# A change to a kernel

A Trainium2 kernel in raw Bass. Each change is traced through the code before it is run; then its result is given, and at the end why.

## The inputs

From the reference program:

~~~python
kernel_name = 'mk_xattn_ffn_d1_seqx_r8_8c0a59'
~~~

The reference program's inputs, by name, type and shape:

~~~text
x: float32 [32, 64, 128]
ctx_1024: float32 [32, 64, 128]
L0_xattn_Wq: float32 [128, 128]
L0_ffn_gate_W: float32 [128, 8]
L0_ffn_W1: float32 [8, 128, 256]
L0_ffn_b1: float32 [8, 256]
L0_ffn_W2: float32 [8, 256, 128]
L0_ffn_b2: float32 [8, 128]
~~~

## The kernel

This version passes the check below.

~~~python
import concourse.bass as bass
from concourse import mybir
from contextlib import ExitStack
fp32 = mybir.dt.float32
fp16 = mybir.dt.float16
i32 = mybir.dt.int32
ALU = mybir.AluOpType
ACT = mybir.ActivationFunctionType
AX = mybir.AxisListType
class Chain:
    def __init__(self, engine, semaphore, base=0):
        self.engine, self.semaphore, self.base, self.count = engine, semaphore, base, 0
    def mark(self, instruction):
        instruction.then_inc(self.semaphore, 1)
        self.count += 1
    def wait(self):
        self.engine.wait_ge(self.semaphore, self.base + self.count)
    def link(self, instruction, meanwhile=None):
        self.mark(instruction)
        if meanwhile:
            meanwhile()
        self.wait()
def xattn_moe(nc, x, ctx, wq, gate_w, w1, b1, w2, b2, out):
    P = 128
    BATCH, SEQ, D = x.shape
    E, _, HID = w1.shape
    TOKENS = BATCH * SEQ
    TILES = TOKENS // P
    TG = 4
    GROUPS = TILES // TG
    GT = TG * P
    C = HID // P
    EPS = 1e-5
    SCALE = float(D) ** -0.5
    MASKED = 1e30
    SX, SW, SH = 16.0, 64.0, 16.0
    FULL = (0, 3)
    FULL_LAST = (0, 7)
    HB = 2 * C
    Y_FREE = 2
    WARM_UP = 9
    PAIRS = E // 2
    NB2 = 3 * 32
    x_v = x.rearrange("b s d -> (b s) d").rearrange("(t p) d -> p t d", p=P)
    ctx_v = ctx.rearrange("b s d -> (b s) d").rearrange("(t p) d -> p t d", p=P)
    out_v = out.rearrange("b s d -> (b s) d").rearrange("(t p) d -> p t d", p=P)
    w1_v = w1.rearrange("e d h -> d e h")
    w2_v = w2.rearrange("e (c p) n -> p (e c) n", p=P)
    def is_split(g, e):
        return e not in (FULL_LAST if isinstance(g, int) and g == GROUPS - 1 else FULL)
    def splits(g, e):
        return g * (E - len(FULL)) + sum(is_split(g, i) for i in range(e + 1))
    stack = ExitStack()
    with stack:
        def sb(name, shape, dt=fp32):
            return stack.enter_context(nc.sbuf_tensor(name, shape, dt))
        def bank(name):
            return stack.enter_context(nc.psum_tensor(name, [P, 512], fp32))
        def sem(name):
            return stack.enter_context(nc.semaphore(name))
        x_sb = sb("x_sb", [P, TILES, D])
        ctx_sb = sb("ctx_sb", [P, TILES, D])
        wq_sb = sb("wq_sb", [P, D])
        gate_sb = sb("gate_sb", [P, E])
        b1_rows = sb("b1_rows", [E * C, P])
        b2_rows = sb("b2_rows", [NB2, D])
        w1_sb = sb("w1_sb", [P, E, HID])
        w2_sb = sb("w2_sb", [P, E, C, D])
        ident = sb("ident", [P, P])
        ident16 = sb("ident16", [P, P], fp16)
        mask = sb("mask", [P, P])
        restart = sb("restart", [P, TG, E])
        half = sb("half", [P, TILES])
        warm = sb("warm", [P, 4 * P], fp16)
        wq_stats = sb("wq_stats", [P, 6])
        wq_mv = sb("wq_mv", [P, 2])
        wq_c = sb("wq_c", [P, D])
        gram = sb("gram", [P, D])
        wqT = sb("wqT", [P, D])
        b1T = sb("b1T", [P, 2, E * C])
        w1_hi = sb("w1_hi", [P, E, HID], fp16)
        w1_lo = sb("w1_lo", [P, E, HID], fp16)
        w2_hi = sb("w2_hi", [P, E, C, D], fp16)
        w2_lo = sb("w2_lo", [P, E, C, D], fp16)
        gate_hi = sb("gate_hi", [P, E], fp16)
        gate_lo = sb("gate_lo", [P, E], fp16)
        b2_cat = sb("b2_cat", [NB2, D], fp16)
        stats = sb("stats", [P, TILES, 6])
        mv = sb("mv", [P, TILES, 2])
        rstd = sb("rstd", [P, TILES])
        xT = sb("xT", [P, TG, P])
        ctxT = sb("ctxT", [P, TG, P])
        keysT = sb("keysT", [P, TG, P])
        values = sb("values", [P, TG, D])
        neg_s = sb("neg_s", [P, TG, P])
        neg_max = sb("neg_max", [P, TG])
        probs = sb("probs", [P, TG, P])
        row_sum = sb("row_sum", [P, TG])
        inv_sum = sb("inv_sum", [P, TG])
        probsT = sb("probsT", [P, TG, P])
        x1 = sb("x1", [P, TG, D])
        stats2 = sb("stats2", [P, TG, 6])
        mv2 = sb("mv2", [P, TG, 2])
        var2 = sb("var2", [P, TG])
        rstd2 = sb("rstd2", [P, TG])
        xf = sb("xf", [P, TG, D])
        logits = sb("logits", [P, TG, E])
        top8 = sb("top8", [P, TG, 8])
        below = sb("below", [P, TG, E])
        gate_exp = sb("gate_exp", [P, TG, E])
        is_second = sb("is_second", [P, TG, E])
        nth = sb("nth", [P, TG, E])
        one_above = sb("one_above", [P, TG])
        above = sb("above", [P, TG, E])
        chosen = sb("chosen", [P, TG, E])
        sum_two = sb("sum_two", [P, TG])
        sum_all = sb("sum_all", [P, TG])
        inv_two = sb("inv_two", [P, TG])
        weight = sb("weight", [P, TG, E])
        weight_y = sb("weight_y", [P, 2, TG, E])
        weight_cat = sb("weight_cat", [P, TG, NB2], fp16)
        weight_catT = sb("weight_catT", [NB2, TG, P], fp16)
        x_hi = sb("x_hi", [P, GROUPS, GT], fp16)
        x_lo = sb("x_lo", [P, GROUPS, GT], fp16)
        h = sb("h", [P, HB, GT])
        h_hi = sb("h_hi", [P, HB, GT], fp16)
        h_lo = sb("h_lo", [P, HB, GT], fp16)
        acc = sb("acc", [P, TILES, D])
        psA, psB, psC, psD = (bank(f"ps{c}") for c in "ABCD")
        psH = [bank(f"psH{i}") for i in range(2)]
        psY = [bank(f"psY{i}") for i in range(2)]
        LOOP_BANKS = {"xT": psA, "ctxT": psB, "keysT": psC, "values": psB, "scores": psA, "probsT": psB, "attn": psA,
                      "xfT": psB}
        HEAD_BANKS = [{"ctxT": p, "xT": q, "keysT": r, "values": p, "scores": q, "probsT": r, "attn": s, "xfT": s}
                      for p, q, r, s in ((psH[0], psH[1], psC, psD), (psY[0], psY[1], psA, psB))]
        FIRST_BANKS = dict(LOOP_BANKS, ctxT=psC, keysT=psY[1], values=psC)
        LAST_BANKS = (psY[1], psA, psB, psC)
        ALL = range(TG)
        HALVES = list(zip((range(0, 2), range(2, 4)), HEAD_BANKS))
        def n_is_last(g, e):
            return isinstance(g, int) and g * E + e == GROUPS * E - 1
        wq_in, small_in = sem("wq_in"), sem("small_in")
        x_in, ctx_in = [sem("x_in0"), sem("x_in1"), sem("x_in_rest")], [sem("ctx_in0"), sem("ctx_in1"), sem("ctx_in_rest")]
        w1_in = [sem(f"w1_in{p}") for p in range(PAIRS)]
        w2_in = [sem(f"w2_in{p}") for p in range(PAIRS)]
        out_done = sem("out_done")
        warm_zero = sem("warm_zero")
        const_zero, const_ready = sem("const_zero"), sem("const_ready")
        prep_ps, gram_ps, gram_ready, wqT_ready = sem("prep_ps"), sem("gram_ps"), sem("gram_ready"), sem("wqT_ready")
        wq_c_ready, b1_ps = sem("wq_c_ready"), sem("b1_ps")
        b1_ready, small_hi, small_lo = sem("b1_ready"), sem("small_hi"), sem("small_lo")
        w1hi_ready, w1lo_ready = [sem(f"w1hi_ready{p}") for p in range(PAIRS)], sem("w1lo_ready")
        w2hi_ready, w2lo_ready = [sem(f"w2hi_ready{p}") for p in range(PAIRS)], sem("w2lo_ready")
        var_ready, rstd_ready = sem("var_ready"), sem("rstd_ready")
        xT_ps, xT_ready, ctxT_ps, ctxT_ready = sem("xT_ps"), sem("xT_ready"), sem("ctxT_ps"), sem("ctxT_ready")
        keysT_ps, keysT_ready, values_ps, values_ready = (
            sem("keysT_ps"), sem("keysT_ready"), sem("values_ps"), sem("values_ready"))
        scores_ps, neg_ready = sem("scores_ps"), sem("neg_ready")
        probs_ready, probsT_ps, probsT_ready = sem("probs_ready"), sem("probsT_ps"), sem("probsT_ready")
        attn_ps = sem("attn_ps")
        x1_ready, var2_ready, rstd2_ready = sem("x1_ready"), sem("var2_ready"), sem("rstd2_ready")
        xf_ready, xfT_ps, xhi_ready, xlo_ready = sem("xf_ready"), sem("xfT_ps"), sem("xhi_ready"), sem("xlo_ready")
        base_ready = sem("base_ready")
        logits_ps, below_ready, gate_exp_ready = sem("logits_ps"), sem("below_ready"), sem("gate_exp_ready")
        cat_ready, catT_ps, catT_ready, b2_ps, b2_added = (
            sem("cat_ready"), sem("catT_ps"), sem("catT_ready"), sem("b2_ps"), sem("b2_added"))
        z_ps, h_ready, hlo0_ready, hlo_ready = sem("z_ps"), sem("h_ready"), sem("hlo0_ready"), sem("hlo_ready")
        y_ps, y_used = sem("y_ps"), sem("y_used")
        dve_chain = sem("dve_chain")
        block = stack.enter_context(nc.Block())
        def tiles(t):
            return t[:, :].rearrange("p (t n) -> p t n", n=P)
        SLOTS = 2 * E
        CAT_T, B2_PRODUCT, B2_ADD = 3, 4, 5
        X_T, KEYS, VALUES, SCORES, PROBS_T, ATTN, XF_T, LOGITS = 11, 12, 13, 14, 17, 19, 23, 26
        X_OUT, KEYS_OUT, VALUES_OUT, EXPS, PROBS_OUT, X_HI, GATE_EXP = 11, 12, 13, 15, 17, 23, 26
        STATS, MAX, RESIDUAL, NORM2, X_LO, GATE_TOP, CHOICE, WEIGHTS = 8, 14, 19, 20, 23, 26, 28, 29
        FIRST_RSTD, RSTD, BASE = 9, 19, 23
        def run(steps, slot):
            for at, first, step in steps:
                for a in range(first, GROUPS):
                    if max(0, (a - 2) * SLOTS + at) == slot:
                        step(a)
        def banks_of(a):
            return FIRST_BANKS if a == 1 else LOOP_BANKS
        def over(ap, n):
            return ap.unsqueeze(2).broadcast_to([P, TG, n])
        @block.sync
        def _(sp):
            sp.dma_start(x_sb[:, 0:TG, :], x_v[:, 0:TG, :]).then_inc(x_in[0], 16)
            sp.dma_start(ctx_sb[:, 0:TG, :], ctx_v[:, 0:TG, :]).then_inc(ctx_in[0], 16)
            def weights(p):
                e = slice(2 * p, 2 * p + 2)
                sp.dma_start(w1_sb[:, e, :], w1_v[:, e, :]).then_inc(w1_in[p], 16)
                sp.dma_start(w2_sb[:, e, :, :].rearrange("p e c n -> p (e c) n"),
                             w2_v[:, 2 * p * C:(2 * p + 2) * C, :]).then_inc(w2_in[p], 16)
            weights(0)
            sp.dma_start(x_sb[:, TG:2 * TG, :], x_v[:, TG:2 * TG, :]).then_inc(x_in[1], 16)
            sp.dma_start(ctx_sb[:, TG:2 * TG, :], ctx_v[:, TG:2 * TG, :]).then_inc(ctx_in[1], 16)
            sp.dma_start(gate_sb[:, :], gate_w).then_inc(small_in, 16)
            sp.dma_start(b1_rows[:, :], b1.rearrange("e (c p) -> (e c) p", p=P)).then_inc(small_in, 16)
            for q in range(3):
                sp.dma_start(b2_rows[32 * q:32 * q + E, :], b2).then_inc(small_in, 16)
            weights(1)
            for p in range(2, PAIRS):
                weights(p)
            sp.dma_start(x_sb[:, 2 * TG:, :], x_v[:, 2 * TG:, :]).then_inc(x_in[2], 16)
            sp.dma_start(ctx_sb[:, 2 * TG:, :], ctx_v[:, 2 * TG:, :]).then_inc(ctx_in[2], 16)
            def store(g):
                sp.wait_ge(y_used, Y_FREE + (g + 1) * E)
                sp.dma_start(out_v[:, bass.ts(g, TG), :], acc[:, bass.ts(g, TG), :]).then_inc(out_done, 16)
            for g in range(0, GROUPS - 1):
                store(g)
            for t in range(0, TG, 2):
                i = (GROUPS - 1) * TG + t
                sp.wait_ge(y_used, Y_FREE + GROUPS * E - 1 + t + 2)
                sp.dma_start(out_v[:, i:i + 2, :], acc[:, i:i + 2, :]).then_inc(out_done, 16)
            sp.wait_ge(out_done, 16 * (GROUPS - 1 + TG // 2))
        @block.tensor
        def _(pe):
            def transposes(bank, src, ts, ready, wait=lambda t: None):
                for t in ts:
                    wait(t)
                    nc.tensor.transpose(tiles(bank)[:, t, :], src[:, t, :], ident[:, :]).then_inc(ready, 1)
            def x_transposes(a, ts, banks):
                transposes(banks["xT"], x_sb[:, bass.ts(a, TG), :], ts, xT_ps)
            def ctx_transposes(a, ts, banks):
                transposes(banks["ctxT"], ctx_sb[:, bass.ts(a, TG), :], ts, ctxT_ps)
            def key_product(a, ts, banks):
                pe.wait_ge(ctxT_ready, a * TG + ts[-1] + 1)
                cols = slice(ts[0] * P, (ts[-1] + 1) * P)
                nc.tensor.matmul(banks["keysT"][:, cols], gram[:, :], ctxT[:, ts[0]:ts[-1] + 1, :], start=True,
                                 stop=True).then_inc(keysT_ps, len(ts))
            def value_product(a, ts, banks):
                pe.wait_ge(ctxT_ready, a * TG + ts[-1] + 1)
                for t in ts:
                    nc.tensor.matmul(tiles(banks["values"])[:, t, :], ctxT[:, t, :], wqT[:, :], start=True,
                                     stop=True).then_inc(values_ps, 1)
            def score_product(a, ts, banks):
                pe.wait_ge(keysT_ready, a * TG + ts[-1] + 1)
                pe.wait_ge(xT_ready, a * TG + ts[-1] + 1)
                for t in ts:
                    nc.tensor.matmul(tiles(banks["scores"])[:, t, :], xT[:, t, :], keysT[:, t, :], start=True,
                                     stop=True).then_inc(scores_ps, 1)
            def probs_transposes(a, ts, banks):
                transposes(banks["probsT"], probs, ts, probsT_ps, lambda t: pe.wait_ge(probs_ready, a * TG + t + 1))
            def attention_product(a, ts, banks):
                pe.wait_ge(probsT_ready, a * TG + ts[-1] + 1)
                pe.wait_ge(values_ready, a * TG + ts[-1] + 1)
                for t in ts:
                    nc.tensor.matmul(tiles(banks["attn"])[:, t, :], probsT[:, t, :], values[:, t, :], start=True,
                                     stop=True).then_inc(attn_ps, 1)
            def xf_transposes(a, ts, banks):
                transposes(banks["xfT"], xf, ts, xfT_ps, lambda t: pe.wait_ge(xf_ready, a * TG + t + 1))
            def logit_product(a):
                pe.wait_ge(xlo_ready, (a + 1) * TG)
                for t in range(TG):
                    o = psC[:, t * E:(t + 1) * E]
                    hi, lo = (v[:, a, t * P:(t + 1) * P] for v in (x_hi, x_lo))
                    nc.tensor.matmul(o, hi, gate_hi[:, :], start=True, stop=False)
                    nc.tensor.matmul(o, hi, gate_lo[:, :], start=False, stop=False)
                    last = nc.tensor.matmul(o, lo, gate_hi[:, :], start=False, stop=True)
                last.then_inc(logits_ps, 1)
            cat_ps = psD[0:NB2, 0:TG * P // 2].bitcast(fp16).rearrange("p (t n) -> p t n", n=P)
            def cat_transposes(g):
                pe.wait_ge(cat_ready, g + 1)
                for t in range(TG):
                    last = nc.tensor.transpose(cat_ps[:, t, :], weight_cat[:, t, :], ident16[:, :])
                last.then_inc(catT_ps, 1)
            def b2_product(g):
                pe.wait_ge(catT_ready, g + 1)
                for t in range(TG):
                    last = nc.tensor.matmul(tiles(psD)[:, t, :], weight_catT[:, t, :], b2_cat[:, :],
                                            start=True, stop=True)
                last.then_inc(b2_ps, 1)
            def hidden_product(g, e):
                u = (g * E + e) * C
                if e == 0:
                    pe.wait_ge(xhi_ready, (g + 1) * TG)
                pe.wait_ge(w1lo_ready, e // 2 + 1)
                for c in range(C):
                    pe.wait_ge(h_ready, u + c - 1)
                    w = slice(c * P, (c + 1) * P)
                    nc.tensor.matmul(psH[c][:, :], w1_hi[:, e, w], x_hi[:, g, :], start=True, stop=False)
                    nc.tensor.matmul(psH[c][:, :], w1_lo[:, e, w], x_hi[:, g, :], start=False, stop=False)
                    if e == 0 and c == 0:
                        pe.wait_ge(xlo_ready, (g + 1) * TG)
                    nc.tensor.matmul(psH[c][:, :], w1_hi[:, e, w], x_lo[:, g, :], start=False,
                                     stop=True).then_inc(z_ps, 1)
            def output_product(g, e):
                n = g * E + e
                i = e % 2
                split = is_split(g, e)
                if split:
                    pe.wait_ge(w2lo_ready, e // 2 + 1)
                else:
                    pe.wait_ge(w2_in[e // 2], 16)
                pe.wait_ge(h_ready, (n + 1) * C)
                pe.wait_ge(y_used, n + 1)
                last_expert = n_is_last(g, e)
                def add_product(t, hidden, weights, start, stop):
                    o = LAST_BANKS[t][:, 0:D] if last_expert else tiles(psY[i])[:, t, :]
                    for c in range(C):
                        last = nc.tensor.matmul(o, hidden[:, C * i + c, t * P:(t + 1) * P], weights[:, e, c, :],
                                                start=start and c == 0, stop=stop and c == C - 1)
                    if stop and (last_expert or t == TG - 1):
                        last.then_inc(y_ps, 1)
                for t in range(TG):
                    if split:
                        add_product(t, h_hi, w2_hi, last_expert or t == 0, False)
                        add_product(t, h_hi, w2_lo, False, False)
                    else:
                        add_product(t, h, w2_sb, True, True)
                if split:
                    pe.wait_ge(hlo_ready, splits(g, e))
                    pe.wait_ge(hlo0_ready, splits(g, e))
                    for t in range(TG):
                        add_product(t, h_lo, w2_hi, False, last_expert or t == TG - 1)
            def key_step(a):
                pe.wait_ge(below_ready, a)
                key_product(a, ALL, LOOP_BANKS)
            def probs_step(a):
                pe.wait_ge(values_ready, (a + 1) * TG)
                probs_transposes(a, ALL, LOOP_BANKS)
            def inputs_step(a):
                pe.wait_ge(ctx_in[2], 16)
                pe.wait_ge(x_in[2], 16)
                ctx_transposes(a, ALL, LOOP_BANKS)
                x_transposes(a, ALL, LOOP_BANKS)
            steps = [(X_T, 2, inputs_step), (KEYS, 2, key_step), (VALUES, 2, lambda a: value_product(a, ALL, LOOP_BANKS)),
                     (SCORES, 2, lambda a: score_product(a, ALL, LOOP_BANKS)), (PROBS_T, 1, probs_step),
                     (ATTN, 1, lambda a: attention_product(a, ALL, LOOP_BANKS)),
                     (XF_T, 1, lambda a: xf_transposes(a, ALL, LOOP_BANKS)), (LOGITS, 1, logit_product)]
            group_steps = {CAT_T: cat_transposes, B2_PRODUCT: b2_product}
            def after(g, slot):
                run(steps, g * SLOTS + slot)
                if slot in group_steps:
                    group_steps[slot](g)
            def group(g):
                for e in range(E):
                    if e < E - 1:
                        hidden_product(g, e + 1)
                    elif g + 1 < GROUPS:
                        hidden_product(g + 1, 0)
                    after(g, 2 * e)
                    output_product(g, e)
                    after(g, 2 * e + 1)
            pe.wait_ge(warm_zero, 1)
            for _ in range(WARM_UP):
                nc.tensor.matmul(psA[:, :], warm[:, 0:P], warm[:, :], start=True, stop=True)
            pe.wait_ge(const_ready, 1)
            pe.wait_ge(wq_in, 16)
            nc.tensor.transpose(psB[:, 0:P], wq_sb[:, :], ident[:, :]).then_inc(prep_ps, 1)
            pe.wait_ge(x_in[0], 16)
            for ts, banks in HALVES:
                x_transposes(0, ts, banks)
            pe.wait_ge(wq_c_ready, 1)
            nc.tensor.matmul(psD[:, 0:D], wq_sb[:, :], wq_c[:, :], start=True, stop=True).then_inc(gram_ps, 1)
            pe.wait_ge(ctx_in[0], 16)
            for ts, banks in HALVES:
                ctx_transposes(0, ts, banks)
            pe.wait_ge(gram_ready, 1)
            pe.wait_ge(wqT_ready, 1)
            for ts, banks in HALVES:
                key_product(0, ts, banks)
                value_product(0, ts, banks)
            for ts, banks in HALVES:
                score_product(0, ts, banks)
            for ts, banks in HALVES:
                probs_transposes(0, ts, banks)
            for ts, banks in HALVES:
                attention_product(0, ts, banks)
            pe.wait_ge(small_in, 16 * 5)
            nc.tensor.transpose(psY[0][:, 0:E * C], b1_rows[:, :], ident[0:E * C, 0:E * C]).then_inc(b1_ps, 1)
            pe.wait_ge(x_in[1], 16)
            x_transposes(1, ALL, FIRST_BANKS)
            pe.wait_ge(ctx_in[1], 16)
            ctx_transposes(1, ALL, FIRST_BANKS)
            key_product(1, ALL, FIRST_BANKS)
            value_product(1, ALL, FIRST_BANKS)
            for ts, banks in HALVES:
                xf_transposes(0, ts, banks)
            score_product(1, ALL, FIRST_BANKS)
            pe.wait_ge(w1lo_ready, 1)
            for ts, banks in HALVES:
                pe.wait_ge(xlo_ready, ts[-1] + 1)
                tok = slice(ts[0] * P, (ts[-1] + 1) * P)
                for c in range(C):
                    w = slice(c * P, (c + 1) * P)
                    nc.tensor.matmul(psH[c][:, tok], w1_hi[:, 0, w], x_hi[:, 0, tok], start=True, stop=False)
                    nc.tensor.matmul(psH[c][:, tok], w1_hi[:, 0, w], x_lo[:, 0, tok], start=False, stop=False)
                    last = nc.tensor.matmul(psH[c][:, tok], w1_lo[:, 0, w], x_hi[:, 0, tok], start=False, stop=True)
                    if ts[-1] == TG - 1:
                        last.then_inc(z_ps, 1)
            pe.wait_ge(small_lo, 1)
            pe.wait_ge(values_ready, 2 * TG)
            logit_product(0)
            for g in range(GROUPS):
                group(g)
        @block.scalar
        def _(act):
            def copy(dst, src, ready, scale=1.0):
                nc.scalar.activation(dst, src, ACT.Copy, scale=scale).then_inc(ready, 1)
            def evacuate(dst, bank, ps, ready, scale=1.0):
                def step(a, ts, banks):
                    act.wait_ge(ps, a * TG + ts[-1] + 1)
                    v = slice(ts[0], ts[-1] + 1)
                    nc.scalar.activation(dst[:, v, :], tiles(banks[bank])[:, v, :], ACT.Copy,
                                         scale=scale).then_inc(ready, len(ts))
                return step
            x_out = evacuate(xT, "xT", xT_ps, xT_ready)
            ctx_out = evacuate(ctxT, "ctxT", ctxT_ps, ctxT_ready)
            keys_out = evacuate(keysT, "keysT", keysT_ps, keysT_ready)
            values_out = evacuate(values, "values", values_ps, values_ready)
            probs_out = evacuate(probsT, "probsT", probsT_ps, probsT_ready)
            def softmax(a, ts, banks):
                for t in ts:
                    act.wait_ge(neg_ready, a * TG + t + 1)
                    nc.scalar.activation(probs[:, t, :], neg_s[:, t, :], ACT.Exp, bias=neg_max[:, t:t + 1],
                                         scale=-1.0, accum_out=row_sum[:, t:t + 1]).then_inc(probs_ready, 1)
            def x_hi_part(a, ts, banks):
                act.wait_ge(xfT_ps, a * TG + ts[-1] + 1)
                cols = slice(ts[0] * P, (ts[-1] + 1) * P)
                nc.scalar.activation(x_hi[:, a, cols], banks["xfT"][:, cols], ACT.Copy,
                                     scale=SX).then_inc(xhi_ready, len(ts))
            def gate_exps(a):
                act.wait_ge(below_ready, a + 1)
                nc.scalar.activation(gate_exp[:, :, :], below[:, :, :], ACT.Exp).then_inc(gate_exp_ready, 1)
            cat_ps = psD[0:NB2, 0:TG * P // 2].bitcast(fp16).rearrange("p (t n) -> p t n", n=P)
            def cat_out(g):
                act.wait_ge(catT_ps, g + 1)
                copy(weight_catT[:, :, :], cat_ps, catT_ready)
            def hidden_relu(g, e):
                n = g * E + e
                for c in range(C):
                    act.wait_ge(z_ps, n * C + c + 1)
                    scale = SH / (SX * SW) if is_split(g, e) else 1.0
                    bias = b1T[:, int(is_split(g, e)), e * C + c:e * C + c + 1]
                    if is_split(g, e):
                        nc.scalar.activation(h_hi[:, C * (e % 2) + c, :], psH[c][:, :], ACT.Relu, bias=bias, scale=scale)
                    nc.scalar.activation(h[:, C * (e % 2) + c, :], psH[c][:, :], ACT.Relu, bias=bias,
                                         scale=scale).then_inc(h_ready, 1)
            def inputs_out(a):
                ctx_out(a, ALL, LOOP_BANKS)
                x_out(a, ALL, LOOP_BANKS)
            steps = [(X_OUT, 2, inputs_out), (KEYS_OUT, 2, lambda a: keys_out(a, ALL, LOOP_BANKS)),
                     (VALUES_OUT, 2, lambda a: values_out(a, ALL, LOOP_BANKS)),
                     (EXPS, 1, lambda a: softmax(a, ALL, LOOP_BANKS)), (PROBS_OUT, 1, lambda a: probs_out(a, ALL, LOOP_BANKS)),
                     (X_HI, 1, lambda a: x_hi_part(a, ALL, LOOP_BANKS)), (GATE_EXP, 1, gate_exps)]
            def after(g, slot):
                run(steps, g * SLOTS + slot)
                if slot == CAT_T:
                    cat_out(g)
            def group(g):
                for e in range(E):
                    if e < E - 1:
                        hidden_relu(g, e + 1)
                    elif g + 1 < GROUPS:
                        hidden_relu(g + 1, 0)
                    after(g, 2 * e)
                    after(g, 2 * e + 1)
            act.dma_start(wq_sb[:, :], wq).then_inc(wq_in, 16)
            def w1_hi_part(p):
                act.wait_ge(w1_in[p], 16)
                copy(w1_hi[:, 2 * p:2 * p + 2, :], w1_sb[:, 2 * p:2 * p + 2, :], w1hi_ready[p], scale=SW)
            def w2_hi_part(p):
                act.wait_ge(w2_in[p], 16)
                copy(w2_hi[:, 2 * p:2 * p + 2, :, :], w2_sb[:, 2 * p:2 * p + 2, :, :], w2hi_ready[p], scale=SW)
            act.wait_ge(prep_ps, 1)
            copy(wqT[:, :], psB[:, 0:P], wqT_ready)
            for ts, banks in HALVES:
                x_out(0, ts, banks)
            act.wait_ge(gram_ps, 1)
            copy(gram[:, :], psD[:, 0:D], gram_ready, scale=-SCALE)
            for ts, banks in HALVES:
                ctx_out(0, ts, banks)
            for ts, banks in HALVES:
                keys_out(0, ts, banks)
            for ts, banks in HALVES:
                softmax(0, ts, banks)
            for ts, banks in HALVES:
                probs_out(0, ts, banks)
            act.wait_ge(b1_ps, 1)
            nc.scalar.activation(b1T[:, 0, :], psY[0][:, 0:E * C], ACT.Copy, scale=SX * SW)
            copy(b1T[:, 1, :], psY[0][:, 0:E * C], b1_ready, scale=SH)
            x_out(1, ALL, FIRST_BANKS)
            ctx_out(1, ALL, FIRST_BANKS)
            keys_out(1, ALL, FIRST_BANKS)
            values_out(1, ALL, FIRST_BANKS)
            for ts, banks in HALVES:
                x_hi_part(0, ts, banks)
            act.wait_ge(b1_ready, 1)
            w1_hi_part(2)
            w2_hi_part(2)
            hidden_relu(0, 0)
            gate_exps(0)
            w1_hi_part(3)
            w2_hi_part(3)
            for g in range(GROUPS):
                group(g)
        @block.gpsimd
        def _(pool):
            nc.gpsimd.memset(ident[:, :], 0.0).then_inc(const_zero, 1)
            nc.gpsimd.memset(ident16[:, :], 0.0).then_inc(const_zero, 1)
            nc.gpsimd.memset(mask[:, :], 0.0).then_inc(const_zero, 1)
            pool.wait_ge(const_zero, 3)
            nc.gpsimd.affine_select(out=ident[:, :], in_=ident[:, :], compare_op=ALU.not_equal, fill=1.0, base=0,
                                    pattern=[[-1, P]], channel_multiplier=1).then_inc(const_ready, 1)
            nc.gpsimd.affine_select(out=ident16[:, :], in_=ident16[:, :], compare_op=ALU.not_equal, fill=1.0,
                                    base=0, pattern=[[-1, P]], channel_multiplier=1).then_inc(const_zero, 1)
            nc.gpsimd.affine_select(out=mask[:, :], in_=mask[:, :], compare_op=ALU.is_ge, fill=MASKED, base=0,
                                    pattern=[[-1, P]], channel_multiplier=1).then_inc(const_zero, 1)
            pool.wait_ge(const_zero, 5)
            nc.gpsimd.memset(mask[SEQ:P, 0:SEQ], MASKED).then_inc(const_zero, 1)
            pool.wait_ge(const_zero, 6)
            nc.gpsimd.memset(restart[:, :, :], 1.0).then_inc(const_zero, 1)
            pool.wait_ge(const_zero, 7)
            nc.gpsimd.memset(restart[:, :, 0:1], 0.0)
            nc.gpsimd.memset(half[:, :], -0.5).then_inc(const_ready, 1)
            nc.gpsimd.memset(weight_cat[:, :, :], 0.0).then_inc(const_ready, 1)
            nc.gpsimd.memset(b2_cat[:, :], 0.0).then_inc(const_ready, 1)
            pool.wait_ge(const_ready, 4)
            def attention_rstd(a, ts):
                v = slice(ts[0], ts[-1] + 1)
                pool.wait_ge(var2_ready, a * TG + ts[-1] + 1)
                nc.gpsimd.tensor_tensor(rstd2[:, v], var2[:, v], half[:, v], ALU.pow).then_inc(rstd2_ready, len(ts))
            def first_rstd(a):
                pool.wait_ge(var_ready, (a + 1) * TG)
                nc.gpsimd.tensor_tensor(rstd[:, bass.ts(a, TG)], mv[:, bass.ts(a, TG), 1], half[:, 0:TG],
                                        ALU.pow).then_inc(rstd_ready, TG)
            def base_sum(a):
                pool.wait_ge(xf_ready, (a + 1) * TG)
                nc.gpsimd.tensor_tensor(acc[:, bass.ts(a, TG), :], x1[:, :, :], xf[:, :, :],
                                        ALU.add).then_inc(base_ready, 1)
            def hidden_lo0(g, e):
                if is_split(g, e):
                    i = C * (e % 2)
                    pool.wait_ge(h_ready, (g * E + e) * C + 1)
                    nc.gpsimd.tensor_tensor(h_lo[:, i, :], h[:, i, :], h_hi[:, i, :],
                                            ALU.subtract).then_inc(hlo0_ready, 1)
            steps = [(FIRST_RSTD, 2, first_rstd), (RSTD, 1, lambda a: attention_rstd(a, ALL)), (BASE, 1, base_sum)]
            def group(g):
                for e in range(E):
                    if e < E - 1:
                        hidden_lo0(g, e + 1)
                    elif g + 1 < GROUPS:
                        hidden_lo0(g + 1, 0)
                    run(steps, g * SLOTS + 2 * e)
                    run(steps, g * SLOTS + 2 * e + 1)
            def weights_hi(p):
                pool.wait_ge(w1_in[p], 16)
                nc.gpsimd.tensor_scalar(w1_hi[:, 2 * p:2 * p + 2, :], w1_sb[:, 2 * p:2 * p + 2, :], SW, None,
                                        ALU.mult).then_inc(w1hi_ready[p], 1)
                pool.wait_ge(w2_in[p], 16)
                nc.gpsimd.tensor_scalar(w2_hi[:, 2 * p:2 * p + 2, :, :], w2_sb[:, 2 * p:2 * p + 2, :, :], SW, None,
                                        ALU.mult).then_inc(w2hi_ready[p], 1)
            first_rstd(0)
            weights_hi(0)
            weights_hi(1)
            for ts, banks in HALVES:
                attention_rstd(0, ts)
            first_rstd(1)
            base_sum(0)
            hidden_lo0(0, 0)
            for g in range(GROUPS):
                group(g)
        @block.vector
        def _(dve):
            def row_stats(t):
                return nc.vector.bn_stats(stats[:, t, :], x_sb[:, t, :])
            def mean_and_var(t0, t1, chain):
                for t in range(t0, t1):
                    last = nc.vector.bn_aggr(mv[:, t, :], stats[:, t, :])
                chain.link(last)
                nc.vector.tensor_scalar(mv[:, t0:t1, 1], mv[:, t0:t1, 1], EPS, None, ALU.add).then_inc(var_ready, t1 - t0)
            def mask_and_max(a, ts, banks):
                dve.wait_ge(scores_ps, a * TG + ts[-1] + 1)
                dve.wait_ge(rstd_ready, (a + 1) * TG)
                for t in ts:
                    nc.vector.tensor_tensor_reduce(
                        out=neg_s[:, t, :], in0=tiles(banks["scores"])[:, t, :], in1=mask[:, :],
                        scale=rstd[:, a * TG + t:a * TG + t + 1],
                        scalar=3e38, op0=ALU.add, op1=ALU.min,
                        accum_out=neg_max[:, t:t + 1]).then_inc(neg_ready, 1)
            def invert_sums(a, ts, chain):
                v = slice(ts[0], ts[-1] + 1)
                dve.wait_ge(probs_ready, a * TG + ts[-1] + 1)
                chain.mark(nc.vector.reciprocal(inv_sum[:, v], row_sum[:, v]))
            def residual(a, ts, banks):
                dve.wait_ge(attn_ps, a * TG + ts[-1] + 1)
                for t in ts:
                    last = nc.vector.scalar_tensor_tensor(
                        out=x1[:, t, :], in0=tiles(banks["attn"])[:, t, :], scalar=inv_sum[:, t:t + 1],
                        in1=x_sb[:, a * TG + t, :], op0=ALU.mult, op1=ALU.add)
                last.then_inc(x1_ready, len(ts))
            def second_stats(a, ts):
                dve.wait_ge(x1_ready, a * TG + ts[-1] + 1)
                for t in ts:
                    last = nc.vector.bn_stats(stats2[:, t, :], x1[:, t, :])
                return last
            def second_variance(a, ts, chain):
                v = slice(ts[0], ts[-1] + 1)
                for t in ts:
                    last = nc.vector.bn_aggr(mv2[:, t, :], stats2[:, t, :])
                chain.link(last)
                nc.vector.tensor_scalar(var2[:, v], mv2[:, v, 1], EPS, None, ALU.add).then_inc(var2_ready, len(ts))
            def residual_and_norm(a, ts, banks, chain):
                chain.wait()
                residual(a, ts, banks)
                chain.link(second_stats(a, ts))
                second_variance(a, ts, chain)
            def second_norm(a, ts):
                for t in ts:
                    dve.wait_ge(rstd2_ready, a * TG + t + 1)
                    nc.vector.tensor_scalar(xf[:, t, :], x1[:, t, :], mv2[:, t, 0:1], rstd2[:, t:t + 1],
                                            ALU.subtract, ALU.mult).then_inc(xf_ready, 1)
            def x_lo_part(a, ts, banks):
                dve.wait_ge(xhi_ready, a * TG + ts[-1] + 1)
                cols = slice(ts[0] * P, (ts[-1] + 1) * P)
                nc.vector.scalar_tensor_tensor(out=x_lo[:, a, cols], in0=banks["xfT"][:, cols], scalar=SX,
                                               in1=x_hi[:, a, cols], op0=ALU.mult,
                                               op1=ALU.subtract).then_inc(xlo_ready, len(ts))
            first, second = top8[:, :, 0], top8[:, :, 1]
            TT = nc.vector.tensor_tensor
            def gate_top(a, chain):
                dve.wait_ge(logits_ps, a + 1)
                chain.link(nc.vector.tensor_scalar(logits[:, :, :], psC[:, 0:TG * E].rearrange("p (t e) -> p t e", e=E),
                                                   1.0 / (SX * SW), None, ALU.mult))
                for t in range(TG):
                    last = nc.vector.max(top8[:, t, :], logits[:, t, :])
                chain.link(last)
                TT(below[:, :, :], logits[:, :, :], over(first, E), ALU.subtract).then_inc(below_ready, 1)
                TT(is_second[:, :, :], logits[:, :, :], over(second, E), ALU.is_equal)
                TT(one_above[:, :], first, second, ALU.is_gt)
                chain.link(TT(above[:, :, :], logits[:, :, :], over(second, E), ALU.is_gt))
            def gate_choice(a, chain, meanwhile):
                between = meanwhile or [None] * 4
                chain.link(nc.vector.tensor_tensor_scan(
                    nth[:, :, :].rearrange("p t e -> p (t e)"), restart[:, :, :].rearrange("p t e -> p (t e)"),
                    is_second[:, :, :].rearrange("p t e -> p (t e)"), 0.0, ALU.mult, ALU.add), between[0])
                chain.link(TT(nth[:, :, :], nth[:, :, :], over(one_above[:, :], E), ALU.add), between[1])
                chain.link(nc.vector.scalar_tensor_tensor(out=chosen[:, :, :], in0=nth[:, :, :], scalar=2.0,
                                                          in1=is_second[:, :, :], op0=ALU.is_le, op1=ALU.mult),
                           between[2])
                chain.link(TT(chosen[:, :, :], chosen[:, :, :], above[:, :, :], ALU.add), between[3])
            def gate_weights(a, chain):
                dve.wait_ge(gate_exp_ready, a + 1)
                chain.link(TT(chosen[:, :, :], chosen[:, :, :], gate_exp[:, :, :], ALU.mult))
                nc.vector.reduce_sum(sum_two[:, :], chosen[:, :, :], axis=AX.X)
                chain.link(nc.vector.reduce_sum(sum_all[:, :], gate_exp[:, :, :], axis=AX.X))
                chain.link(nc.vector.scalar_tensor_tensor(out=sum_two[:, :], in0=sum_all[:, :], scalar=1e-8,
                                                          in1=sum_two[:, :], op0=ALU.mult, op1=ALU.add))
                chain.link(nc.vector.reciprocal(inv_two[:, :], sum_two[:, :]))
                chain.link(TT(weight[:, :, :], chosen[:, :, :], over(inv_two[:, :], E), ALU.mult))
                if a >= 2:
                    dve.wait_ge(y_used, Y_FREE + (a - 1) * E)
                if a >= 1:
                    dve.wait_ge(catT_ps, a)
                nc.vector.tensor_scalar(weight_y[:, a % 2, :, :], weight[:, :, :], 1.0 / (SH * SW), None, ALU.mult)
                nc.vector.tensor_scalar(weight_cat[:, :, 64:64 + E], weight[:, :, :], SX, None, ALU.mult)
                chain.link(nc.vector.tensor_scalar(weight_cat[:, :, 0:E], weight[:, :, :], SX, None, ALU.mult))
                nc.vector.scalar_tensor_tensor(out=weight_cat[:, :, 32:32 + E], in0=weight[:, :, :], scalar=SX,
                                               in1=weight_cat[:, :, 0:E], op0=ALU.mult,
                                               op1=ALU.subtract).then_inc(cat_ready, 1)
                dve.wait_ge(cat_ready, a + 1)
            def hidden_lo(g, e):
                if is_split(g, e):
                    i = C * (e % 2) + 1
                    dve.wait_ge(h_ready, (g * E + e + 1) * C)
                    nc.vector.tensor_tensor(h_lo[:, i, :], h[:, i, :], h_hi[:, i, :],
                                            ALU.subtract).then_inc(hlo_ready, 1)
            def add_expert(g, e):
                n = g * E + e
                dve.wait_ge(y_ps, n + 1)
                if e == 0:
                    dve.wait_ge(base_ready, g + 1)
                else:
                    dve.wait_ge(y_used, Y_FREE + n)
                for t in range(TG):
                    o = acc[:, g * TG + t, :]
                    y = tiles(psY[e % 2])[:, t, :]
                    if n_is_last(g, e):
                        dve.wait_ge(y_ps, n + t + 1)
                        y = LAST_BANKS[t][:, 0:D]
                    last = nc.vector.scalar_tensor_tensor(out=o, in0=y, scalar=weight_y[:, g % 2, t, e:e + 1], in1=o,
                                                          op0=ALU.mult, op1=ALU.add)
                    if n_is_last(g, e):
                        last.then_inc(y_used, 1)
                if not n_is_last(g, e):
                    last.then_inc(y_used, 1)
            def add_b2(g):
                dve.wait_ge(b2_ps, g + 1)
                dve.wait_ge(y_used, Y_FREE + g * E + 3)
                o = acc[:, bass.ts(g, TG), :]
                nc.vector.scalar_tensor_tensor(out=o, in0=tiles(psD), scalar=1.0 / (SX * SW), in1=o,
                                               op0=ALU.mult, op1=ALU.add).then_inc(b2_added, 1)
                dve.wait_ge(b2_added, g + 1)
            def statistics(a):
                dve.wait_ge(x_in[2], 16)
                for t in range(a * TG, (a + 1) * TG):
                    last = row_stats(t)
                chain.link(last)
                mean_and_var(a * TG, (a + 1) * TG, chain)
            def second_variance_step(a):
                invert_sums(a, ALL, chain)
                residual_and_norm(a, ALL, LOOP_BANKS, chain)
            def choice_step(a):
                gate_choice(a, chain, None)
            steps = [(STATS, 2, statistics), (MAX, 2, lambda a: mask_and_max(a, ALL, banks_of(a))),
                     (RESIDUAL, 1, second_variance_step), (NORM2, 1, lambda a: second_norm(a, ALL)),
                     (X_LO, 1, lambda a: x_lo_part(a, ALL, LOOP_BANKS)), (GATE_TOP, 1, lambda a: gate_top(a, chain)),
                     (CHOICE, 1, choice_step), (WEIGHTS, 1, lambda a: gate_weights(a, chain))]
            def after(g, slot):
                run(steps, g * SLOTS + slot)
                if slot == B2_ADD:
                    add_b2(g)
            def group(g):
                for e in range(E):
                    if e < E - 1:
                        hidden_lo(g, e + 1)
                    elif g + 1 < GROUPS:
                        hidden_lo(g + 1, 0)
                    after(g, 2 * e)
                    add_expert(g, e)
                    after(g, 2 * e + 1)
            nc.vector.memset(warm[:, :], 0.0).then_inc(warm_zero, 1)
            dve.sem_inc(y_used, Y_FREE)
            chain = Chain(dve, dve_chain)
            dve.wait_ge(wq_in, 16)
            chain.link(nc.vector.bn_stats(wq_stats[:, :], wq_sb[:, :]))
            chain.link(nc.vector.bn_aggr(wq_mv[:, :], wq_stats[:, :]))
            nc.vector.tensor_scalar(wq_c[:, :], wq_sb[:, :], wq_mv[:, 0:1], None, ALU.subtract).then_inc(wq_c_ready, 1)
            dve.wait_ge(x_in[0], 16)
            for t in range(TG):
                last = row_stats(t)
            chain.link(last)
            mean_and_var(0, TG, chain)
            def first_values(ts, banks):
                v = slice(ts[0], ts[-1] + 1)
                dve.wait_ge(values_ps, ts[-1] + 1)
                nc.vector.tensor_copy(values[:, v, :], tiles(banks["values"])[:, v, :]).then_inc(values_ready, 2)
            def w1_lo_part(p):
                dve.wait_ge(w1hi_ready[p], 1)
                w = (slice(None), slice(2 * p, 2 * p + 2), slice(None))
                nc.vector.scalar_tensor_tensor(out=w1_lo[w], in0=w1_sb[w], scalar=SW, in1=w1_hi[w],
                                               op0=ALU.mult, op1=ALU.subtract).then_inc(w1lo_ready, 1)
            def w2_lo_part(p):
                dve.wait_ge(w2hi_ready[p], 1)
                w = (slice(None), slice(2 * p, 2 * p + 2), slice(None), slice(None))
                nc.vector.scalar_tensor_tensor(out=w2_lo[w], in0=w2_sb[w], scalar=SW, in1=w2_hi[w],
                                               op0=ALU.mult, op1=ALU.subtract).then_inc(w2lo_ready, 1)
            def small_parts():
                dve.wait_ge(small_in, 16 * 5)
                dve.wait_ge(const_ready, 4)
                nc.vector.tensor_scalar(gate_hi[:, :], gate_sb[:, :], SW, None, ALU.mult)
                rows = [slice(32 * q, 32 * q + E) for q in range(3)]
                for r in rows:
                    last = nc.vector.tensor_scalar(b2_cat[r, :], b2_rows[r, :], SW, None, ALU.mult)
                last.then_inc(small_hi, 1)
                dve.wait_ge(small_hi, 1)
                nc.vector.scalar_tensor_tensor(out=gate_lo[:, :], in0=gate_sb[:, :], scalar=SW, in1=gate_hi[:, :],
                                               op0=ALU.mult, op1=ALU.subtract)
                nc.vector.scalar_tensor_tensor(out=b2_cat[rows[2], :], in0=b2_rows[rows[2], :], scalar=SW,
                                               in1=b2_cat[rows[2], :], op0=ALU.mult,
                                               op1=ALU.subtract).then_inc(small_lo, 1)
            for ts, banks in HALVES:
                first_values(ts, banks)
                mask_and_max(0, ts, banks)
            w1_lo_part(0)
            small_parts()
            for ts, banks in HALVES:
                invert_sums(0, ts, chain)
            chain.wait()
            for ts, banks in HALVES:
                residual(0, ts, banks)
            for ts, banks in HALVES:
                chain.mark(second_stats(0, ts))
            chain.wait()
            for ts, banks in HALVES:
                second_variance(0, ts, chain)
            dve.wait_ge(x_in[1], 16)
            for t in range(TG, 2 * TG):
                last = row_stats(t)
            chain.mark(last)
            for ts, banks in HALVES:
                second_norm(0, ts)
            chain.wait()
            mean_and_var(TG, 2 * TG, chain)
            w2_lo_part(0)
            for ts, banks in HALVES:
                x_lo_part(0, ts, banks)
            mask_and_max(1, ALL, FIRST_BANKS)
            w1_lo_part(1)
            gate_top(0, chain)
            gate_choice(0, chain, [lambda: w2_lo_part(1), lambda: hidden_lo(0, 0), None, None])
            gate_weights(0, chain)
            for p in range(2, PAIRS):
                w1_lo_part(p)
                w2_lo_part(p)
            for g in range(GROUPS):
                group(g)
_INS = ['x', 'ctx_1024', 'L0_xattn_Wq', 'L0_ffn_gate_W', 'L0_ffn_W1', 'L0_ffn_b1', 'L0_ffn_W2', 'L0_ffn_b2']
_OUTS = [((32, 64, 128), 'float32')]
def kernel(**inputs):
    import numpy as _np
    import concourse.bacc as _bacc
    from concourse import mybir as _mybir
    from concourse.bass_utils import run_bass_kernel_spmd as _run
    nc = _bacc.Bacc("TRN2", target_bir_lowering=False, num_devices=1)
    arrays, args = {}, []
    for name in _INS:
        a = _np.ascontiguousarray(inputs[name])
        arrays[f"in_{name}_dram"] = a
        args.append(nc.dram_tensor(f"in_{name}_dram", a.shape, _mybir.dt.from_np(a.dtype), kind="ExternalInput").ap())
    for i, (shape, dtype) in enumerate(_OUTS):
        dt = _mybir.dt.from_np(_np.dtype(dtype))
        args.append(nc.dram_tensor(f"out_{i}_dram", shape, dt, kind="ExternalOutput").ap())
    xattn_moe(nc, *args)
    r = _run(nc, [arrays], core_ids=[0])
    return r.results[0]["out_0_dram"]
~~~

## The check

Each version is built for the chip and then run in the instruction-level simulator with its race detector on. The run must end, and the outputs must be finite and agree with the reference within bounds. A version can fail by a data race, a semaphore race, a deadlock, NaN or inf, wrong values, a read of memory that it has not written, or a refusal by the build. The simulator fills memory that was never written with NaN and refuses most reads of bytes that still belong to an earlier tile. The race detector takes semaphore waits and drains, with what follows from them, as order. Queue order serves between TensorE's matmuls and transposes, except in the row-tile case below; on another engine it does not order a compute instruction's write after an earlier compute instruction's read, whatever the distance. It also counts as data races, when nothing orders them, two engines on one PSUM bank and 32-partition quadrant, reads included; two matmuls from different row tiles of one tiling mode into one bank and quadrant; and two Pool instructions in which different Q7 cores both read or both write the same 16 partitions, the cores being counted from each operand's start partition. A wait on an engine's compute instruction covers its earlier compute instructions. Most reads of SBUF or PSUM bytes last written under another tensor's name are refused, padding included.

## Change 1, to the kernel above

~~~diff
--- before.py
+++ after.py
@@ -172,10 +172,10 @@
             return t[:, :].rearrange("p (t n) -> p t n", n=P)
         SLOTS = 2 * E
         CAT_T, B2_PRODUCT, B2_ADD = 3, 4, 5
-        X_T, KEYS, VALUES, SCORES, PROBS_T, ATTN, XF_T, LOGITS = 11, 12, 13, 14, 17, 19, 23, 26
-        X_OUT, KEYS_OUT, VALUES_OUT, EXPS, PROBS_OUT, X_HI, GATE_EXP = 11, 12, 13, 15, 17, 23, 26
-        STATS, MAX, RESIDUAL, NORM2, X_LO, GATE_TOP, CHOICE, WEIGHTS = 8, 14, 19, 20, 23, 26, 28, 29
-        FIRST_RSTD, RSTD, BASE = 9, 19, 23
+        X_T, KEYS, VALUES, SCORES, PROBS_T, ATTN, XF_T, LOGITS = 11, 13, 14, 14, 19, 21, 25, 28
+        X_OUT, KEYS_OUT, VALUES_OUT, EXPS, PROBS_OUT, X_HI, GATE_EXP = 11, 13, 14, 15, 19, 25, 28
+        STATS, MAX, RESIDUAL, NORM2, X_LO, GATE_TOP, CHOICE, WEIGHTS = 8, 14, 21, 22, 25, 28, 29, 31
+        FIRST_RSTD, RSTD, BASE = 9, 21, 25
         def run(steps, slot):
             for at, first, step in steps:
                 for a in range(first, GROUPS):
@@ -255,7 +255,7 @@
             def logit_product(a):
                 pe.wait_ge(xlo_ready, (a + 1) * TG)
                 for t in range(TG):
-                    o = psC[:, t * E:(t + 1) * E]
+                    o = psD[:, t * E:(t + 1) * E]
                     hi, lo = (v[:, a, t * P:(t + 1) * P] for v in (x_hi, x_lo))
                     nc.tensor.matmul(o, hi, gate_hi[:, :], start=True, stop=False)
                     nc.tensor.matmul(o, hi, gate_lo[:, :], start=False, stop=False)
@@ -316,9 +316,6 @@
                     pe.wait_ge(hlo0_ready, splits(g, e))
                     for t in range(TG):
                         add_product(t, h_lo, w2_hi, False, last_expert or t == TG - 1)
-            def key_step(a):
-                pe.wait_ge(below_ready, a)
-                key_product(a, ALL, LOOP_BANKS)
             def probs_step(a):
                 pe.wait_ge(values_ready, (a + 1) * TG)
                 probs_transposes(a, ALL, LOOP_BANKS)
@@ -327,7 +324,7 @@
                 pe.wait_ge(x_in[2], 16)
                 ctx_transposes(a, ALL, LOOP_BANKS)
                 x_transposes(a, ALL, LOOP_BANKS)
-            steps = [(X_T, 2, inputs_step), (KEYS, 2, key_step), (VALUES, 2, lambda a: value_product(a, ALL, LOOP_BANKS)),
+            steps = [(X_T, 2, inputs_step), (KEYS, 2, lambda a: key_product(a, ALL, LOOP_BANKS)), (VALUES, 2, lambda a: value_product(a, ALL, LOOP_BANKS)),
                      (SCORES, 2, lambda a: score_product(a, ALL, LOOP_BANKS)), (PROBS_T, 1, probs_step),
                      (ATTN, 1, lambda a: attention_product(a, ALL, LOOP_BANKS)),
                      (XF_T, 1, lambda a: xf_transposes(a, ALL, LOOP_BANKS)), (LOGITS, 1, logit_product)]
@@ -393,7 +390,6 @@
                     if ts[-1] == TG - 1:
                         last.then_inc(z_ps, 1)
             pe.wait_ge(small_lo, 1)
-            pe.wait_ge(values_ready, 2 * TG)
             logit_product(0)
             for g in range(GROUPS):
                 group(g)
@@ -624,7 +620,7 @@
             TT = nc.vector.tensor_tensor
             def gate_top(a, chain):
                 dve.wait_ge(logits_ps, a + 1)
-                chain.link(nc.vector.tensor_scalar(logits[:, :, :], psC[:, 0:TG * E].rearrange("p (t e) -> p t e", e=E),
+                chain.link(nc.vector.tensor_scalar(logits[:, :, :], psD[:, 0:TG * E].rearrange("p (t e) -> p t e", e=E),
                                                    1.0 / (SX * SW), None, ALU.mult))
                 for t in range(TG):
                     last = nc.vector.max(top8[:, t, :], logits[:, t, :])
~~~

### Trace

1. Diff in order.
   - Slot constants: PROBS_T 17→19, ATTN 19→21, XF_T 23→25, LOGITS 26→28, KEYS 12→13, VALUES 13→14. The ACT, DVE and Pool partners follow. X_T (11), SCORES, EXPS, MAX, STATS and FIRST_RSTD stay.
   - `logit_product`: output moves from psC to psD, columns 0..31.
   - `key_step`, with `pe.wait_ge(below_ready, a)`, is removed; `key_product` is called directly (psC).
   - The head loses `pe.wait_ge(values_ready, 2 * TG)` before `logit_product(0)`.
   - `gate_top` reads psD.

2. Numbers. TOKENS = 2048, TILES = 16, GROUPS = 4, E = 8, C = 2, SLOTS = 16. `run` places step a at max(0, (a-2)*16 + at). For a=1: PROBS_T slot 3, ATTN 5, XF_T 9, LOGITS 12, all in group 0. For a=2: X_T slot 11, KEYS 13, VALUES and SCORES 14 in group 0, then 19, 21, 25, 28, that is, 3, 5, 9, 12 in group 1.

3. Does `logit_product(0)` overwrite live psD data? Earlier users are gram, attn of half 0 and xfT of half 0. The last readers are ACT `x_hi_part` and DVE `x_lo_part`. `pe.wait_ge(xlo_ready, 4)` covers DVE, and each `x_lo_part` waited on `xhi_ready`, so it covers ACT too. The removed `values_ready` wait guarded psC from `values_out(1)`, and psC is no longer written here. Closed.

4. psD inside the loop, a=1, group 0. `cat_transposes(0)` at slot 3 waits `cat_ready >= 1`, and `gate_weights(0)` comes after `gate_top(0)`'s linked read of psD. `b2_product(0)` is at slot 4 and waits `catT_ready`. `add_b2(0)` reads at DVE slot 5 and waits `b2_added`. `logit_product(1)` at slot 12 waits `xlo_ready >= 8`, incremented by DVE at slot 9, after `add_b2(0)`. `cat_transposes(1)` waits `cat_ready >= 2`, after `gate_top(1)`. The last trip, a=3 in group 2, has the same shape. The four start=True groups in the bank run one after another; per the Trainium skill's PSUM page `first_mm` clears bits, not data, so finished columns survive. Closed.

5. Does dropping `below_ready` expose psC? `key_product(2)` waits `ctxT_ready >= 12`. That comes from ACT `ctx_out(2)`, issued after `values_out(1)`, which read psC; a wait on an engine's compute instruction covers its earlier compute instructions. `key_product(3)` waits 16, past `keys_out(2)`. No logits are in psC any more. Closed.

6. Deadlock check. ACT slot 12 `gate_exps(1)` needs DVE `gate_top(1)` at slot 12, which needs PE logits at slot 12, which need DVE `x_lo_part(1)` at slot 9. DVE slot 5 runs the residual first, on PE ATTN at slot 5, and Pool RSTD at slot 5 feeds DVE NORM2 at slot 6. XF_T at slot 9 follows. Weights at slot 15 precede `add_expert(1,0)`. PE slot 14 follows `hidden_product(1,0)`, whose `xlo_ready >= 8` was met at slot 9. No cycle appears.

7. psA and psB within one a. Values into psB wait `ctxT_ready`; scores into psA wait `xT_ready`; probsT into psB waits `values_ready`; attn into psA waits `probsT_ready`, which follows DVE's score reads through `neg_ready` and `probs_ready`; xfT into psB waits `xf_ready`, after attention and therefore after `probs_out`. These survive the shift.

8. psB between consecutive a. `xf_transposes(1)` writes psB at slot 9. Its readers are ACT `x_hi_part(1)`, `banks["xfT"][:, cols]`, and DVE `x_lo_part(1)`, both at slot 9. The next writer is `inputs_step(2)` at slot 11: `ctx_transposes(a, ALL, LOOP_BANKS)` into psB. Which PE wait before slot 11 covers those readers? `inputs_step` itself waits only `ctx_in[2]` and `x_in[2]`, both input DMAs.

9. With the old constants XF_T(1) stood at slot 7 and LOGITS(1) at slot 10. `logit_product(1)` began with `pe.wait_ge(xlo_ready, 8)`, just ahead of slot 11, and that ordered both readers. The new LOGITS slot is 12, behind `inputs_step(2)`. The wait now comes after the write.

10. Other PE waits between slot 9 and slot 11. The sequence is: e=5 `hidden_product(0,6)`, slot 10 (empty), `output_product(0,5)`, slot 11.
   - `hidden_product(0,6)`: `h_ready >= 11` and `>= 12`. Value 12 is the second chunk of `hidden_relu(0,5)`, issued by ACT in its e=4 block before slots 8 and 9, so before `x_hi_part(1)`.
   - The `xlo_ready` wait in `hidden_product` exists only for e == 0.
   - `output_product(0,5)`: `h_ready >= 12`, the same; `y_used >= 6`, which with Y_FREE = 2 means `add_expert` n=3, whereas DVE's `x_lo_part(1)` follows `add_expert` n=4.
   - `hlo_ready >= splits(0,5) = 4`: experts 1, 2, 4, 5. DVE `hidden_lo(0,5)` is issued at the start of its e=4 block, before slot 9.
   - `hlo0_ready >= 4`: Pool `hidden_lo0(0,5)`, dependent only on relu chunk 10 and its own queue, before Pool slot 9.
   - `w1lo_ready` and `w2lo_ready` are met by head work.
   None reaches either read.

11. Could an indirect link help? Pool BASE at slot 9 waits `xf_ready`, which precedes `x_lo_part`, and no PE wait in the window depends on it. `xhi_ready >= 8` is first awaited by PE in `hidden_product(1,0)`, slot 14. So the transpose into psB columns 0..127 and up is unordered against ACT's read and DVE's read of all 512 columns: same bank, same quadrants. The PSUM page says a TensorE write against a reader there is not arbitrated and raises a collision error.

12. The pattern repeats: `inputs_step(3)` at group 1 slot 11 against `x_hi_part(2)` and `x_lo_part(2)` at group 1 slot 9, with the first `xlo_ready` wait that covers them again at slot 12. On psA the same step is safe: DVE `residual(1)` reads attn at slot 5, before `xf_ready`, which XF_T awaited.

13. Ranking. The psD move and the removed waits hold, and no cycle was found. The missing edge on psB is independent of timing: no wait orders the slot 11 write after the slot 9 reads. If the transpose actually wins, x_hi or x_lo would also be damaged, but the race is met first. The forecast is a data race on psB.

Verdict before the run: it fails with a data race (chance of passing: 4 in 100).

### Result

The version failed with a data race.

~~~text
PsumBankConflict: PSUM bank conflict (core 0): PE WRITE(psB) and the earlier Activation READ(psB) both use PSUM bank 1, partitions 0-31, and nothing orders them: the earlier instruction is Activation instruction #55 and engine PE is only synchronized with Activation instructions through #54.
Prior Instruction I-1572 : ACT Activation out=[dt.float16@x_hi_set+512:[[2048, 128], [1, 512]]] in=[dt.float32@psB_set:[[512, 128], [1, 512]], 0, 16, 0] func=ActivationFunctionType.Copy  update:S[xhi_ready]+=4
Current Instruction I-434 :  PE Matmult wait:S[x_in_rest]>=16 out=[dt.float32@psB_set:[[512, 128], [1, 128]]] in=[dt.float32@ident_set:[[128, 128], [1, 128]], dt.float32@ctx_sb_set+1024:[[2048, 128], [1, 128]]] start_tensor_calc=True stop_tensor_calc=True is_transpose=True tile_size=(128, 128) tile_position=(0, 0)  update:S[ctxT_ps]++1
~~~

## Trying a fix

Step 8 found this fault: PE instruction I-434, the `ctx_transposes` write into psB, waits only for the inputs (`x_in_rest`), while ACT's `x_hi_part(1)`, I-1572 (Activation #55), still reads psB. PE is synchronized only through #54. `inputs_step(a)` needs `xlo_ready` at a * TG.

~~~diff
--- before.py
+++ after.py
@@ -321,4 +321,5 @@
                 probs_transposes(a, ALL, LOOP_BANKS)
             def inputs_step(a):
+                pe.wait_ge(xlo_ready, a * TG)
                 pe.wait_ge(ctx_in[2], 16)
                 pe.wait_ge(x_in[2], 16)
~~~

For a=2 the wait asks for 8 and for a=3 for 12, the counts after `x_lo_part(a - 1)`. That DVE read itself waited on `xhi_ready`, so both readers of psB are covered. Both run at slot 9 and need only PE work issued by then, so a wait at slot 11 adds no cycle. The psC and psD reuse and the shifted SBUF buffers recount clean; an overlooked ordering there is the remaining risk. Chance of passing: 93 in 100.

The patched version passed the check.

The pass confirms that the one added wait orders both psB readers before `ctx_transposes`, at a=2 and, through the same function, at a=3; the patched version was not run on a chip. The patch cures the fault and keeps the whole change. It gives up the overlap of `inputs_step(a)`, the psA transposes included, with `x_lo_part(a - 1)`.

## Why change 1 failed

The deciding rule is in the check: two engines on one PSUM bank and 32-partition quadrant need an order. Before the change, with both readers at slot 7, the `xlo_ready` wait of `logit_product(1)` at slot 10 supplied it, ahead of `inputs_step(2)`, and so did the waits for `h_ready` 12 and `hlo_ready` 4, which no longer reach the readers at slot 9.

The Trainium skill's PSUM page says that the hardware does not arbitrate and that an overlap raises a collision error with wrong reads. On a chip the run could therefore end with that error and wrong values when timing lets the two meet (not run).

The trace in hindsight. The forecast of a data race on psB was right. Steps 8 to 10 decided it, and their counts hold: `h_ready` 12, `y_used` 6 and `splits(0,5)` 4, none of which reaches the readers. The first result confirms the Activation half of the pair. The DVE read and the repeat at a=3 in step 12 follow from the code but are not named by the message. The pass of the patched version, with only the added wait, supports the closings in steps 3 to 7 on the psD move, the removed waits and deadlock.

To carry over. When pipeline slots are shifted in a software-scheduled kernel, list for each reused PSUM bank the wait that ordered its last readers before the next writer, and check that this wait, even if it belongs to an unrelated step, is still issued before that writer and still covers those readers, or that another wait orders the two.
